# A change to a kernel

A Trainium2 kernel in raw Bass. Each change is traced through the code before it is run; then its result is given, and at the end why.

## The inputs

From the reference program:

~~~python
kernel_name = 'mk_perceiver_d1_seqx_r4_9be328'
~~~

The reference program's inputs, by name, type and shape:

~~~text
x: float32 [16, 64, 256]
ctx_1024: float32 [16, 1601, 256]
L0_xattn_Wq: float32 [256, 256]
L0_xattn_bq: float32 [256]
L0_xattn_Wk: float32 [256, 256]
L0_xattn_bk: float32 [256]
L0_xattn_Wv: float32 [256, 256]
L0_xattn_bv: float32 [256]
L0_xattn_Wo: float32 [256, 256]
L0_xattn_bo: float32 [256]
L0_attn_Wqkv: float32 [256, 768]
L0_attn_bqkv: float32 [768]
L0_attn_Wout: float32 [256, 256]
L0_attn_bout: float32 [256]
L0_ffn_wg: float32 [256, 8]
L0_ffn_W: float32 [8, 256, 256]
L0_ffn_b: float32 [8, 256]
~~~

## The kernel

This version passes the check below. Parts that the changes do not touch are left out, as marked.

~~~python
import numpy as np
import concourse.bass as bass
from concourse import mybir
from contextlib import ExitStack
P = 128
D = 256
KT = D // P
HEADS = 16
DH = D // HEADS
B = 16
SQ = 64
SK = 1601
NCH = -(-SK // P)
SKP = SK + SK % 2
LAST = SK - (NCH - 1) * P
HP = HEADS // 2
TILES = B * SQ // P
E = 8
CAP = B * SQ // E
EPS = 1e-5
VW = 66
OW = 65
NPAR = 4
NSB = 3
C_ID, C_TRI, C_MASK, C_J, C_DESC, C_ROPE = 0, 128, 256, 264, 266, 274
NCONST = C_ROPE + 2 * DH
NPIECE = -(-SK // 512)
KUNITS = KT * NPIECE
VUNITS = -(-NCH // 2)
MUNITS = HP * NPIECE
NF = KUNITS + VUNITS + MUNITS + 2
F_V, F_M, F_S = KUNITS, KUNITS + VUNITS, KUNITS + VUNITS + MUNITS
SLOTS = [list(range(2 * k, 2 * k + 2)) for k in range(4)]
_m = F_M
for _k in range(4, NCH):
    _take = 3 if _k < 8 else 4
    SLOTS.append(([F_V + _k - 4] if _k - 4 < VUNITS else []) + list(range(_m, _m + _take)))
    _m += _take
SLOTS[-1] += [F_S, F_S + 1]
GPS_CHUNKS = [7, 8, 9, 10, 11, 12]
DVE_CHUNKS = [k for k in range(NCH) if k not in GPS_CHUNKS]
def piece(n):
    return n * 512, min(512, SK - n * 512)
def keys_of(k):
    return k * P, (P if k < NCH - 1 else LAST)
ONES2 = float(np.array([0x3F803F80], np.uint32).view(np.float32)[0])
class Step:
    def __init__(self, i, u):
        self.i, self.u, self.par = i, u, u % 2
        self.front = i is not None or u < B
        self.attend = i is not None or 1 <= u <= B
        self.tail = i is not None or u >= 2
    def at(self, n, c):
        return n * self.u + c if self.i is None else self.i * (2 * n) + (n * self.u + c)
    def half(self, c):
        return self.u // 2 + c if self.i is None else self.i + (self.u // 2 + c)
def wait(eng, sem, step, n, c):
    if step.i is None and n * step.u + c <= 0:
        return
    assert n * step.u + c >= 0
    eng.wait_ge(sem, step.at(n, c))
def run_steps(eng, emit, upto, last):
    emit(Step(None, 0))
    emit(Step(None, 1))
    with eng.Fori(0, (upto - 2) // 2) as i:
        emit(Step(i, 2))
        emit(Step(i, 3))
    for u in range(upto, last):
        emit(Step(None, u))
def last_use(k, slots_now, slots_before):
    for j in range(k - 1, -1, -1):
        if slots_now[j] == slots_now[k]:
            return j
    n = len(slots_before)
    for j in range(n - 1, -1, -1):
        if slots_before[j] == slots_now[k]:
            return j - n
    raise ValueError(k)
POS = {f: n for n, f in enumerate(f for slot in SLOTS for f in slot)}
F_BANK = [n % 2 for n in range(NF)]
V_READ = POS[F_M - 1] + 1
S_BANK = [h % NSB for h in range(2 * NCH)]
P_SLOT = [[(k + par) % NPAR for k in range(NCH)] for par in range(2)]
F_PREV = [last_use(f, F_BANK, F_BANK) for f in range(NF)]
S_PREV = [last_use(h, S_BANK, S_BANK) for h in range(2 * NCH)]
P_PREV = [[last_use(k, P_SLOT[par], P_SLOT[1 - par]) for k in range(NCH)] for par in range(2)]
def build(nc, x, ctxT, wqT, wkT, wvT, bqk, woT, wqkv, wout, brows, wg, weT, be, consts, out):
    f32, bf16 = mybir.dt.float32, mybir.dt.bfloat16
    ALU, ACT, AX = mybir.AluOpType, mybir.ActivationFunctionType, mybir.AxisListType
    ctx = ExitStack()
    with ctx:
        def sb(name, shape, dt=f32):
            return ctx.enter_context(nc.sbuf_tensor(name, shape, dt))
        def sem(name):
            return ctx.enter_context(nc.semaphore(name))
# ... lines 96 to 100 left out
        ones_f = sb("ones_f", [P, P])
        half_neg = sb("half_neg", [P, TILES])
        x_all = sb("x_all", [P, TILES * D])
        att_all = sb("att_all", [P, TILES * D])
        cbuf = [sb(f"cbuf{p}", [P, KT, SK]) for p in range(2)]
        clow = [sb(f"clow{p}", [P, KT, SK], bf16) for p in range(2)]
# ... lines 107 to 136 left out
        q_dram = [nc.dram_tensor(f"q_parts{n}", [B, P, KT, P], bf16, kind="Internal").ap() for n in range(2)]
        st0 = sb("st0", [P, TILES, 6])
        mv0 = sb("mv0", [P, TILES, 2])
        ve0 = sb("ve0", [P, TILES])
        rs0 = sb("rs0", [P, TILES])
        wo_sb = sb("wo_sb", [P, KT, D])
        wqkv_sb = sb("wqkv_sb", [P, KT, 3 * D])
# ... lines 144 to 153 left out
        h1, att2 = room[:, 5120:5376], room[:, 5376:5632]
        att_b, xb = room[:, 5632:5888], room[:, 5888:6144]
        room1 = kstack[1][:, :, :].rearrange("p a n -> p (a n)").bitcast(f32)
        x1, x2, x2b, h2, y = (room1[:, n * D:(n + 1) * D] for n in range(5))
# ... lines 158 to 161 left out
        stats, mv, ve, rs = sb("stats", [P, 2, 6]), sb("mv", [P, 2, 2]), sb("ve", [P, 2]), sb("rs", [P, 2])
        lg, ex, eq, mask, keep, wgt, cum = (sb(n, [P, E]) for n in ("lg", "ex", "eq", "mask", "keep", "wgt", "cum"))
        one1 = sb("one1", [P, 6])
        wT = sb("wT", [E, P])
        ps_front = ctx.enter_context(nc.psum_tensor("ps_front", [P, 2, 512], f32))
        ps_score = ctx.enter_context(nc.psum_tensor("ps_score", [P, NSB, 512], f32))
        ps_out = ctx.enter_context(nc.psum_tensor("ps_out", [P, 2, 512], f32))
        ps_tile = ctx.enter_context(nc.psum_tensor("ps_tile", [P, 512], f32))
        ld_x, ld_c, ld_w, ld_wq, ld_b, ld_t, ld_e = (
            sem(n) for n in ("ld_x", "ld_c", "ld_w", "ld_wq", "ld_b", "ld_t", "ld_e"))
        ones_set, chain0, ve0_rdy, rs0_rdy = (sem(n) for n in ("ones_set", "chain0", "ve0_rdy", "rs0_rdy"))
        fills_set = sem("fills_set")
        h0_rdy, h0T_ps, h0T_rdy, q_ps, q_rdy, qbd_rdy, q_sent, w_rdy = (
            sem(n) for n in ("h0_rdy", "h0T_ps", "h0T_rdy", "q_ps", "q_rdy", "qbd_rdy", "q_sent", "w_rdy"))
# ... lines 176 to 182 left out
        plow_dve, plow_gps = sem("plow_dve"), sem("plow_gps")
        out_copied, out_summed, att_done = sem("out_copied"), sem("out_summed"), sem("att_done")
        ev = {n: sem("t_" + n) for n in (
            "att_b", "attT_ps", "attT", "o_ps", "xb", "x1", "st1", "ag1", "ve1", "rs1",
            "h1", "h1T_ps", "h1T", "qk_ps", "qk", "v_ps", "v", "rotA", "rotB", "rot",
            "rT_ps", "rT", "kbd", "s_ps0", "s_ps1", "smax0", "smax1", "sub0", "sub1", "sexp",
            "ssum", "srec", "pT_ps0", "pT_ps1", "pT0", "pT1", "pv_ps", "att2", "att2T_ps", "att2T",
            "w_ps", "x1b", "x2", "st2", "ag2", "ve2", "rs2", "h2", "h2T_ps", "h2T",
            "lg_ps", "lg", "lmax", "lneg", "eqd", "eqm", "mask", "ex", "gate", "loc_ps",
            "keep", "cum", "wgt", "wT_ps", "wT", "b_ps", "y0", "y", "out",
            "e_ps0", "e_ps1", "e_ps2", "e_ps3")}
        y_step = sem("t_y_step")
        block = ctx.enter_context(nc.Block())
        def c_high(par, k, n0, n):
            return cbuf[par][:, k, :].bitcast(bf16)[:, 2 * n0 + 1:2 * (n0 + n):2]
        def p_high(slot, c0, n):
            return prob[slot][:, :].bitcast(bf16)[:, 2 * c0 + 1:2 * (c0 + n):2]
        @block.sync
        def _(sp):
            sp.dma_start(x_all[:, :].rearrange("p (t d) -> p t d", t=TILES),
                         x.rearrange("(t p) d -> p t d", p=P)).then_inc(ld_x, 16)
            sp.dma_start(wq_sb, wqT.rearrange("(k p) n -> p k n", p=P)).then_inc(ld_wq, 16)
            sp.dma_start(cbuf[0][:, :, :], ctxT[0].rearrange("(k p) n -> p k n", p=P)).then_inc(c_loaded[0], 16)
            def steps(step):
                par = step.par
                now, nxt = step.at(1, 0), step.at(1, 2)
                wait(sp, score_done, step, 2 * NCH, -2 * NCH)
                sp.wait_ge(q_sent, 32)
                for g, n in enumerate((0, 0, 1)):
                    src = q_dram[n][bass.ds(now, 1)] if step.i is not None else q_dram[n][step.u:step.u + 1]
                    for r in range(4):
                        sp.dma_start(qstack[par][32 * g:32 * g + 32, :, :]
                                     .rearrange("p (t r) c -> p r t c", r=4)[:, r],
                                     src[0, 32 * r:32 * r + 32]).then_inc(q_loaded, 16)
                for t in range(KT):
                    wait(sp, front_free, step, NF, NPIECE * (t + 1))
                    for g, src in enumerate((khigh, klow, khigh)):
                        for r in range(4):
                            sp.dma_start(kstack[par][32 * g:32 * g + 32, 4 * t + r, 0:SK],
                                         src[32 * r:32 * r + 32, t, :]).then_inc(k_stacked[t], 16)
                if step.i is not None or step.u + 2 < B:
                    wait(sp, front_done, step, NF, V_READ)
                    src = ctxT[nxt] if step.i is None else ctxT[bass.ds(nxt, 1)][0]
                    sp.dma_start(cbuf[par][:, :, :], src.rearrange("(k p) n -> p k n", p=P))\
                        .then_inc(c_loaded[par], 16)
            sp.wait_ge(q_ps, 4)
            sp.dma_start(cbuf[1][:, :, :], ctxT[1].rearrange("(k p) n -> p k n", p=P)).then_inc(c_loaded[1], 16)
            sp.wait_ge(qbd_rdy, 4)
            sp.dma_start(q_dram[0].rearrange("b p t c -> p b t c"), qbd_hi).then_inc(q_sent, 16)
            sp.dma_start(q_dram[1].rearrange("b p t c -> p b t c"), qbd_lo).then_inc(q_sent, 16)
            sp.wait_ge(q_sent, 32)
            run_steps(sp, steps, B - 2, B)
            sp.wait_ge(front_done, NF * (B - 1) + V_READ)
            for k in range(KT):
                sp.dma_start(we_sb[k].rearrange("p (e n) -> p e n", e=E),
                             weT.rearrange("e (k p) n -> k p e n", p=P)[k]).then_inc(ld_e, 16)
            with sp.Fori(0, TILES) as tile:
                row = sp.snap(tile * P)
                sp.wait_ge(ev["y"], tile + 1)
                sp.wait_ge(ld_x, 16)
                sp.dma_start(out[bass.ds(row, P), :], y[:, :]).then_inc(ev["out"], 16)
            sp.wait_ge(ev["out"], 16 * TILES)
        @block.gpsimd
        def _(pool):
            nc.gpsimd.memset(ones_f[:, :], 1.0).then_inc(ones_set, 1)
            nc.gpsimd.memset(half_neg[:, :], -0.5).then_inc(ones_set, 1)
            pool.dma_start(cst[:, :], consts).then_inc(ld_c, 16)
            pool.dma_start(w_f[0][:, :, :], wkT.rearrange("(k p) n -> p k n", p=P)).then_inc(ld_w, 16)
            pool.dma_start(w_f[1][:, :, :], wvT.rearrange("(k p) n -> p k n", p=P)).then_inc(ld_w, 16)
            pool.dma_start(bcol[:, :, :], bqk).then_inc(ld_b, 16)
            pool.dma_start(wo_sb[:, :, :], woT.rearrange("(k p) n -> p k n", p=P)).then_inc(ld_t, 16)
            pool.dma_start(wqkv_sb[:, :, :], wqkv.rearrange("(k p) n -> p k n", p=P)).then_inc(ld_t, 16)
            pool.dma_start(wout_sb[:, :, :], wout.rearrange("(k p) n -> p k n", p=P)).then_inc(ld_t, 16)
            pool.dma_start(wg_sb[:, :, :], wg.rearrange("(k p) n -> p k n", p=P)).then_inc(ld_t, 16)
            pool.dma_start(be_sb[:, :], be).then_inc(ld_t, 16)
            pool.dma_start(brow[:, :, :].rearrange("p a n -> p (a n)"), brows.partition_broadcast(P)).then_inc(ld_t, 16)
            pool.wait_ge(ones_set, 2)
            pool.wait_ge(ve0_rdy, 1)
            nc.gpsimd.tensor_tensor(rs0[:, :], ve0[:, :], half_neg[:, :], ALU.pow).then_inc(rs0_rdy, 1)
            def low_context(step, par):
                for k in range(KT):
                    for a, n in ((0, 801), (801, 800)):
                        nc.gpsimd.tensor_tensor(clow[par][:, k, a:a + n], cbuf[par][:, k, a:a + n],
                                                c_high(par, k, a, n), ALU.subtract).then_inc(clow_done, 1)
            pool.wait_ge(c_loaded[0], 16)
            low_context(None, 0)
            def steps(step):
                par = step.par
                if step.i is not None or step.u + 1 < B:
                    pool.wait_ge(c_loaded[1 - par], ctx_value(step))
                    wait(pool, front_done, step, NF, -NF + V_READ)
                    low_context(step, 1 - par)
                if step.attend:
                    b = 1 - par
                    for k in GPS_CHUNKS:
                        _, n = keys_of(k)
                        slot = P_SLOT[b][k]
                        wait(pool, exp_done, step, 2 * NCH, 2 * k + 2 - 2 * NCH)
                        wait(pool, pv_done, step, NCH, P_PREV[b][k] + 1 - NCH)
                        nc.gpsimd.tensor_tensor(plow[slot][0:n, :], prob[slot][0:n, :], p_high(slot, 0, HP * P)[0:n],
                                                ALU.subtract).then_inc(plow_gps, 1)
            def ctx_value(step):
                if step.i is None:
                    return 16 * ((step.u + 1) // 2 + 1)
                return step.i * 16 + 16 * ((step.u + 1) // 2 + 1)
            run_steps(pool, steps, B - 2, B + 2)
            with pool.Fori(0, TILES) as tile:
                for n in range(2):
                    pool.wait_ge(ev[("ve1", "ve2")[n]], tile + 1)
                    nc.gpsimd.tensor_tensor(rs[:, n:n + 1], ve[:, n:n + 1], half_neg[:, 0:1], ALU.pow)\
                        .then_inc(ev[("rs1", "rs2")[n]], 1)
        @block.tensor
        def _(pe):
            pe.wait_ge(ld_c, 16)
            for t in range(TILES):
                pe.wait_ge(h0_rdy, t + 1)
                if t >= 2:
# ... lines 300 to 304 left out
            pe.wait_ge(ld_wq, 16)
            pe.wait_ge(h0T_rdy, TILES)
            for o in range(KT):
                for half in range(2):
                    for k, hT in enumerate((h0T, h0T2)):
                        mm = nc.tensor.matmul(ps_score[:, half, :] if o == 0 else ps_out[:, half, :],
                                              wq_sb[:, k, o * P:(o + 1) * P], hT[:, half * 512:half * 512 + 512],
                                              start=(k == 0), stop=(k == KT - 1))
                    mm.then_inc(q_ps, 1)
            pe.wait_ge(w_rdy, 4)
            def front_unit(step, f):
# ... lines 316 to 318 left out
                if f < F_V:
# ... lines 320 to 322 left out
                    for j, (w, c, k) in enumerate(terms):
                        rhs = clow[par][:, k, n0:n0 + nn] if c else c_high(par, k, n0, nn)
                        mm = nc.tensor.matmul(bank[:, 0:nn], w[0][:, k, t * P:(t + 1) * P], rhs,
                                              start=(j == 0), stop=(j == len(terms) - 1))
                elif f < F_M:
                    for a, c in enumerate(range(2 * (f - F_V), min(2 * (f - F_V) + 2, NCH))):
                        n0, nn = keys_of(c)
                        terms = [(w, hi, k) for k in range(KT) for w, hi in ((w_hi, 1), (w_lo, 1), (w_hi, 0))]
                        for j, (w, hi, k) in enumerate(terms):
                            lhs = c_high(par, k, n0, nn) if hi else clow[par][:, k, n0:n0 + nn]
                            mm = nc.tensor.matmul(bank[0:nn, a * D:(a + 1) * D], lhs, w[1][:, k, :],
                                                  start=(j == 0), stop=(j == len(terms) - 1))
                elif f < F_S:
# ... lines 336 to 340 left out
                    mm = nc.tensor.matmul(bank[:, 0:nn], qstack[par][0:96, hp, :], kstack[par][0:96, hp, n0:n0 + nn],
                                          start=True, stop=True)
                else:
                    wait(pe, shift_ready, step, 1, 1)
                    for j in range(4):
# ... lines 346 to 349 left out
            def score_half(step, h):
                k, e = divmod(h, 2)
                n0, nn = keys_of(k)
                par = 1 - step.par
                wait(pe, exp_done, step, 2 * NCH, S_PREV[h] + 1 - 2 * NCH)
                for j in range(4):
                    hp = 4 * e + j
                    mm = nc.tensor.matmul(ps_score[0:nn, S_BANK[h], j * P:(j + 1) * P],
                                          kstack[par][0:98, hp, n0:n0 + nn], qstack[par][0:98, hp, :],
                                          start=True, stop=True)
                mm.then_inc(score_done, 1)
            def weigh(step, k, back):
                b = (step.par + back) % 2
                n0, nn = keys_of(k)
                slot = P_SLOT[b][k]
                if k in GPS_CHUNKS:
                    wait(pe, plow_gps, step, len(GPS_CHUNKS), GPS_CHUNKS.index(k) + 1 - back * len(GPS_CHUNKS))
                else:
                    wait(pe, plow_dve, step, len(DVE_CHUNKS), DVE_CHUNKS.index(k) + 1 - back * len(DVE_CHUNKS))
                if k == 0:
                    wait(pe, out_copied, step, 1, -back)
                for hp in range(HP):
                    o = ps_out[:, hp // 4, (hp % 4) * OW:(hp % 4 + 1) * OW]
                    for part in range(2):
                        lhs = plow[slot][0:nn, hp * P:(hp + 1) * P] if part else p_high(slot, hp * P, P)[0:nn]
                        mm = nc.tensor.matmul(o, lhs, vstack[b][0:nn, k, hp, 0:OW],
                                              start=(k == 0 and part == 0 and hp % 4 == 0),
                                              stop=(k == NCH - 1 and part == 1 and hp % 4 == 3),
                                              skip_group_check=True)
                mm.then_inc(pv_done, 1)
            def steps(step):
                for k in range(NCH):
                    if k >= 2 and step.attend:
                        weigh(step, k - 2, 1)
                    if k < 2 and step.tail:
                        weigh(step, NCH - 2 + k, 2)
                    if step.attend:
                        if k == 0:
                            if step.i is None and step.u == 1:
                                pe.wait_ge(fills_set, 7)
                            wait(pe, front_free, step, NF, 0)
                        score_half(step, 2 * k)
                        score_half(step, 2 * k + 1)
                    if step.front:
                        if k == 0:
                            pe.wait_ge(c_loaded[step.par], step.half(1) * 16)
                            wait(pe, clow_done, step, 4, 4)
                        for f in SLOTS[k]:
                            front_unit(step, f)
            run_steps(pe, steps, B, B + 2)
            def transposes(src, n, need, free, done, tile):
                pe.wait_ge(ev[need], tile + 1)
                if free is not None:
                    pe.wait_ge(ev[free[0]], tile + free[1])
                for j in range(n):
                    mm = nc.tensor.transpose(ps_tile[:, j * P:(j + 1) * P], src[:, j * P:(j + 1) * P], ident)
                mm.then_inc(ev[done], 1)
            def product(lhsT, rhs, n, need, free, done, tile):
                pe.wait_ge(ev[need], tile + 1)
                if free is not None:
                    pe.wait_ge(ev[free], tile + 1)
                for k in range(KT):
                    mm = nc.tensor.matmul(ps_tile[:, 0:n], lhsT[:, k, :], rhs(k), start=(k == 0), stop=(k == KT - 1))
                mm.then_inc(ev[done], 1)
            pe.wait_ge(ld_t, 16 * 6)
            pe.wait_ge(ld_e, 16 * KT)
            pe.wait_ge(ones_set, 2)
            with pe.Fori(0, TILES) as tile:
                transposes(att_b, 2, "att_b", ("y", 0), "attT_ps", tile)
                product(attT, lambda k: wo_sb[:, k, :], D, "attT", None, "o_ps", tile)
                transposes(h1, 2, "h1", None, "h1T_ps", tile)
                product(h1T, lambda k: wqkv_sb[:, k, 0:2 * D], 2 * D, "h1T", None, "qk_ps", tile)
                product(h1T, lambda k: wqkv_sb[:, k, 2 * D:3 * D], D, "qk", None, "v_ps", tile)
                transposes(rot, 4, "rot", ("v", 1), "rT_ps", tile)
                for g in range(2):
                    pe.wait_ge(ev["kbd"], tile + 1)
                    if g == 1:
                        pe.wait_ge(ev["sub0"], tile + 1)
                    for b in range(2):
                        mm = nc.tensor.matmul(ps_tile[64 * b:64 * b + 64, :], qkT[:, g, 64 * b:64 * b + 64], kbd[:, g, b, :],
                                              start=True, stop=True)
                    mm.then_inc(ev[f"s_ps{g}"], 1)
                for g in range(2):
                    transposes(sc[:, g, :], 4, "sexp", ("sub1", 1) if g == 0 else ("pT0", 1), f"pT_ps{g}", tile)
                pe.wait_ge(ev["pT1"], tile + 1)
                for hp in range(HP):
                    for b in range(2):
                        mm = nc.tensor.matmul(ps_tile[64 * b:64 * b + 64, hp * 32:(hp + 1) * 32],
                                              pT[:, hp, 64 * b:64 * b + 64],
                                              vbd[b][:, hp, :, :].rearrange("p j d -> p (j d)"), start=True, stop=True)
                mm.then_inc(ev["pv_ps"], 1)
                transposes(att2, 2, "att2", None, "att2T_ps", tile)
                product(att2T, lambda k: wout_sb[:, k, :], D, "att2T", None, "w_ps", tile)
                transposes(h2, 2, "h2", None, "h2T_ps", tile)
                product(h2T, lambda k: wg_sb[:, k, :], E, "h2T", None, "lg_ps", tile)
                pe.wait_ge(ev["mask"], tile + 1)
                pe.wait_ge(ev["cum"], tile)
                nc.tensor.matmul(ps_tile[:, 0:E], tri, mask[:, :], start=True, stop=False)
                nc.tensor.matmul(ps_tile[:, 0:E], ones_f[:, :], cum[:, :], start=False, stop=True).then_inc(ev["loc_ps"], 1)
                pe.wait_ge(ev["wgt"], tile + 1)
                nc.tensor.transpose(ps_tile[0:E, 0:P], wgt[:, :], ident).then_inc(ev["wT_ps"], 1)
                pe.wait_ge(ev["wT"], tile + 1)
                nc.tensor.matmul(ps_tile[:, 0:D], wT[:, :], be_sb[:, :], start=True, stop=True).then_inc(ev["b_ps"], 1)
                for n in range(E // 2):
                    if n == 0:
                        pe.wait_ge(ev["y0"], tile + 1)
                    else:
                        pe.wait_ge(y_step, tile * E + 2 * n)
                    for k in range(KT):
                        mm = nc.tensor.matmul(ps_tile[:, :], h2T[:, k, :], we_sb[k][:, 2 * n * D:2 * (n + 1) * D],
                                              start=(k == 0), stop=(k == KT - 1))
                    mm.then_inc(ev[f"e_ps{n}"], 1)
        @block.scalar
        def _(act):
            for t in range(TILES):
                act.wait_ge(h0T_ps, t + 1)
                for k, hT in enumerate((h0T, h0T2)):
                    cp = nc.scalar.copy(hT[:, t * P:(t + 1) * P], ps_front[:, t % 2, k * P:(k + 1) * P])
                cp.then_inc(h0T_rdy, 1)
            def steps(step):
                par = step.par
                for k in range(NCH):
                    if k == 2 and step.tail:
                        wait(act, pv_done, step, NCH, -NCH)
                        wait(act, att_done, step, 2, -4)
                        nc.scalar.copy(osb2[:, :, :], ps_out[:, :, 0:4 * OW]).then_inc(out_copied, 1)
                    if step.attend:
                        b = 1 - par
                        _, nn = keys_of(k)
                        slot = P_SLOT[b][k]
                        for e in range(2):
                            h = 2 * k + e
                            wait(act, score_done, step, 2 * NCH, h + 1 - 2 * NCH)
                            if e == 0:
                                wait(act, pv_done, step, NCH, P_PREV[b][k] + 1 - NCH)
                            nc.scalar.activation(prob[slot][0:nn, e * 512:e * 512 + 512],
                                                 ps_score[0:nn, S_BANK[h], :], ACT.Exp).then_inc(exp_done, 1)
                    if step.front:
                        for f in SLOTS[k]:
                            if f >= F_M and f < F_S:
                                continue
                            wait(act, front_done, step, NF, POS[f] + 1)
                            bank = ps_front[:, F_BANK[POS[f]], :]
                            if f < F_V:
                                t, n = divmod(f, NPIECE)
                                n0, nn = piece(n)
                                if n == 0:
                                    wait(act, k_stacked[t], step, 192, 0)
                                nc.scalar.activation(khigh[:, t, n0:n0 + nn], bank[:, 0:nn], ACT.Identity,
                                                     bias=bcol[:, 1, t:t + 1]).then_inc(high_done, 1)
                            elif f < F_M:
                                c0 = 2 * (f - F_V)
                                nch = min(2, NCH - c0)
                                rows = P if c0 + nch < NCH else LAST
                                if f == F_V:
                                    wait(act, pv_done, step, NCH, -NCH)
                                nc.scalar.copy(vstack[par][0:rows, c0:c0 + nch, :, 0:32],
                                               bank[0:rows, 0:nch * D].rearrange("p (c h d) -> p c h d", c=nch, h=HP))\
                                    .then_inc(high_done, 1)
                            else:
                                h0_ = 4 * (f - F_S)
                                nc.scalar.copy(qstack[par][96:98, h0_:h0_ + 4, :],
                                               bank[96:98, :].rearrange("p (h c) -> p h c", h=4)).then_inc(front_free, 1)
            run_steps(act, steps, B, B + 2)
            def evacuate(dst, n, need, done, tile):
                act.wait_ge(ev[need], tile + 1)
                nc.scalar.copy(dst, ps_tile[:, 0:n]).then_inc(ev[done], 1)
            flat = lambda a: a[:, :, :].rearrange("p a b -> p (a b)")
            with act.Fori(0, TILES) as tile:
                evacuate(flat(attT), D, "attT_ps", "attT", tile)
                evacuate(flat(h1T), D, "h1T_ps", "h1T", tile)
                evacuate(flat(qkT), 2 * D, "rT_ps", "rT", tile)
                for g in range(2):
                    act.wait_ge(ev[f"sub{g}"], tile + 1)
                    nc.scalar.activation(sc[:, g, :], sc[:, g, :], ACT.Exp).then_inc(ev["sexp"], 1) if g == 1 else \
                        nc.scalar.activation(sc[:, g, :], sc[:, g, :], ACT.Exp)
                for g in range(2):
                    evacuate(flat(pT)[:, g * 512:(g + 1) * 512], 512, f"pT_ps{g}", f"pT{g}", tile)
                evacuate(flat(att2T), D, "att2T_ps", "att2T", tile)
                evacuate(flat(h2T), D, "h2T_ps", "h2T", tile)
                act.wait_ge(ev["lneg"], tile + 1)
                nc.scalar.activation(ex[:, :], lg[:, :], ACT.Exp, bias=one1[:, 1:2], accum_out=one1[:, 2:3])\
                    .then_inc(ev["ex"], 1)
                act.wait_ge(ev["wT_ps"], tile + 1)
                nc.scalar.copy(wT[:, :], ps_tile[0:E, 0:P]).then_inc(ev["wT"], 1)
        @block.vector
        def _(dve):
            count = [0]
            def link(ins):
                count[0] += 1
                ins.then_inc(chain0, 1)
                dve.wait_ge(chain0, count[0])
            nc.vector.memset(kstack[0][96:98, :, :].rearrange("p a n -> p (a n)").bitcast(f32), ONES2).then_inc(fills_set, 1)
            for p in range(2):
                nc.vector.memset(vstack[p][:, :, :, 64:66], 1.0).then_inc(fills_set, 1)
            dve.wait_ge(ld_x, 16)
            for t in range(TILES):
                st = nc.vector.bn_stats(st0[:, t, :], x_all[:, t * D:(t + 1) * D])
            link(st)
            for t in range(TILES):
                ag = nc.vector.bn_aggr(mv0[:, t, :], st0[:, t, :])
            link(ag)
# ... lines 552 to 556 left out
            dve.wait_ge(rs0_rdy, 1)
            for t in range(TILES):
                if t >= 4:
                    dve.wait_ge(h0T_ps, t - 3)
                nc.vector.tensor_scalar(h0[:, t % 4, :], x_all[:, t * D:(t + 1) * D], mv0[:, t, 0:1], rs0[:, t:t + 1],
                                        ALU.subtract, ALU.mult).then_inc(h0_rdy, 1)
            dve.wait_ge(ld_w, 32)
            for n in range(2):
                nc.vector.tensor_copy(w_hi[n][:, :, :], w_f[n][:, :, :]).then_inc(w_rdy, 1)
            dve.wait_ge(w_rdy, 2)
            for n in range(2):
                nc.vector.tensor_tensor(w_lo[n][:, :, :], w_f[n][:, :, :], w_hi[n][:, :, :], ALU.subtract)\
                    .then_inc(w_rdy, 1)
            for o in range(KT):
                for half in range(2):
                    dve.wait_ge(q_ps, 2 * o + half + 1)
                    last = nc.vector.tensor_scalar(
                        qT[o][:, half * 512:half * 512 + 512], ps_score[:, half, :] if o == 0 else ps_out[:, half, :],
                        DH ** -0.5, bq4[:, o:o + 1], ALU.mult, ALU.add)
            link(last)
            for o in range(KT):
                last = nc.vector.tensor_copy(qhi[o][:, :], qT[o][:, :])
            link(last)
            for o in range(KT):
                last = nc.vector.tensor_tensor(qlo[o][:, :], qT[o][:, :], qhi[o][:, :], ALU.subtract)
            link(last)
            for o in range(KT):
                for src, dst in ((qhi[o], qbd_hi), (qlo[o], qbd_lo)):
                    for j in range(2):
                        last = nc.vector.tensor_scalar(dst[:, :, o, j * SQ:(j + 1) * SQ],
                                                       src[:, :].rearrange("p (b q) -> p b q", b=B), jmask[:, j:j + 1], None,
                                                       ALU.mult)
                    last.then_inc(qbd_rdy, 1)
            dve.wait_ge(q_sent, 32)
            nc.vector.memset(kstack[1][96:98, :, :].rearrange("p a n -> p (a n)").bitcast(f32), ONES2).then_inc(fills_set, 1)
            nc.vector.memset(cum[:, :], 0.0).then_inc(fills_set, 1)
            for b in range(2):
                nc.vector.memset(vbd[b][:, :, :, :], 0.0).then_inc(fills_set, 1)
            def low_prob(step, k):
                b = 1 - step.par
                _, nn = keys_of(k)
                slot = P_SLOT[b][k]
                wait(dve, exp_done, step, 2 * NCH, 2 * k + 2 - 2 * NCH)
                wait(dve, pv_done, step, NCH, P_PREV[b][k] + 1 - NCH)
                nc.vector.tensor_tensor(plow[slot][0:nn, :], prob[slot][0:nn, :], p_high(slot, 0, HP * P)[0:nn],
                                        ALU.subtract).then_inc(plow_dve, 1)
            def steps(step):
                par = step.par
                for k in range(NCH):
                    if step.attend and k >= 1 and k - 1 in DVE_CHUNKS:
                        low_prob(step, k - 1)
                    if k == 3 and step.tail:
                        wait(dve, out_copied, step, 1, -1)
                        nc.vector.reciprocal(orec[:, :], osb[:, :, 64])
                        nc.vector.tensor_tensor(osum[:, :, :], osb[:, :, 0:32], osb[:, :, 32:64], ALU.add)\
                            .then_inc(out_summed, 1)
                        wait(dve, out_summed, step, 1, -1)
                        col = step.half(-1) * D
                        rows = slice(64 * par, 64 * par + 64)
                        for j in range(2):
                            half = slice(64 * j, 64 * j + 64)
                            dst = att_all[rows, bass.ds(col, D)] if step.i is not None else att_all[rows, col:col + D]
                            nc.vector.tensor_tensor(
                                dst.rearrange("p (h j d) -> p h j d", h=HP, j=2)[:, :, j, :],
                                osum[half, :, j * DH:(j + 1) * DH],
                                orec[half, :].unsqueeze(2).to_broadcast([64, HP, DH]), ALU.mult).then_inc(att_done, 1)
                    if step.front:
                        for f in SLOTS[k]:
# ... lines 625 to 637 left out
                            elif f < F_M:
                                c0 = 2 * (f - F_V)
                                nch = min(2, NCH - c0)
                                rows = P if c0 + nch < NCH else LAST
                                v = vstack[par][0:rows, c0:c0 + nch, :, :]
                                nc.vector.tensor_tensor(v[:, :, :, 32:64],
# ... lines 644 to 659 left out
            def tt(out_, a, b, op, done, tile, need=(), back=False):
                for n in need:
                    dve.wait_ge(ev[n], tile + 1)
                nc.vector.tensor_tensor(out_, a, b, op).then_inc(ev[done], 1)
            def normalise(n, src, dst, src_ev, tile, between):
                a = n + 1
                dve.wait_ge(ev[src_ev], tile + 1)
                nc.vector.bn_stats(stats[:, n, :], src[:, :]).then_inc(ev[f"st{a}"], 1)
                dve.wait_ge(ev[f"st{a}"], tile + 1)
                between()
                nc.vector.bn_aggr(mv[:, n, :], stats[:, n, :]).then_inc(ev[f"ag{a}"], 1)
                dve.wait_ge(ev[f"ag{a}"], tile + 1)
                nc.vector.tensor_scalar_add(ve[:, n:n + 1], mv[:, n, 1:2], EPS).then_inc(ev[f"ve{a}"], 1)
                dve.wait_ge(ev[f"rs{a}"], tile + 1)
                nc.vector.tensor_scalar(dst[:, :], src[:, :], mv[:, n, 0:1], rs[:, n:n + 1], ALU.subtract, ALU.mult)\
                    .then_inc(ev[f"h{a}"], 1)
            dve.wait_ge(ld_t, 16 * 6)
            dve.wait_ge(att_done, 2 * B)
            with dve.Fori(0, TILES) as tile:
                col = tile * D
                tt(att_b[:, :], att_all[:, bass.ds(col, D)], brow[:, 0, :], ALU.add, "att_b", tile)
                tt(xb[:, :], x_all[:, bass.ds(col, D)], brow[:, 1, :], ALU.add, "xb", tile)
                tt(x1[:, :], ps_tile[:, 0:D], xb[:, :], ALU.add, "x1", tile, ("o_ps", "xb"))
# ... lines 683 to 698 left out
                for a in range(2):
                    part = rot[:, a * D:(a + 1) * D].rearrange("p (h d) -> p h d", d=DH)
                    tab = rope[:, a * DH:(a + 1) * DH].unsqueeze(1).to_broadcast([P, HEADS, DH])
                    last = nc.vector.tensor_tensor(part, part, tab, ALU.mult)
                last.then_inc(ev["rot"], 1)
                dve.wait_ge(ev["rT"], tile + 1)
                for g in range(2):
                    for b in range(2):
                        last = nc.vector.tensor_tensor(
                            kbd[:, g, b, :].rearrange("p (h k) -> p h k", h=8),
                            qkT[:, 2 + g, 64 * b:64 * b + 64].unsqueeze(1).to_broadcast([P, 8, SQ]),
                            mask8.unsqueeze(2).to_broadcast([P, 8, SQ]), ALU.mult)
                last.then_inc(ev["kbd"], 1)
                for g in range(2):
# ... lines 713 to 715 left out
                    tt(sc[:, g, :].rearrange("p (h k) -> p h k", h=8), sview,
                       smax[:, 8 * g:8 * g + 8].unsqueeze(2).to_broadcast([P, 8, SQ]), ALU.subtract, f"sub{g}", tile,
                       (f"smax{g}",))
                dve.wait_ge(ev["sexp"], tile + 1)
                nc.vector.reduce_sum(ssum[:, :], sc[:, :, :].rearrange("p g (h k) -> p (g h) k", h=8), AX.X)\
                    .then_inc(ev["ssum"], 1)
                dve.wait_ge(ev["ssum"], tile + 1)
                nc.vector.reciprocal(srec[:, :], ssum[:, :]).then_inc(ev["srec"], 1)
                tt(att2[:, :].rearrange("p (h d) -> p h d", d=DH), ps_tile[:, 0:D].rearrange("p (h d) -> p h d", d=DH),
                   srec[:, :].unsqueeze(2).to_broadcast([P, HEADS, DH]), ALU.mult, "att2", tile, ("pv_ps", "srec"))
                tt(x2[:, :], ps_tile[:, 0:D], x2b[:, :], ALU.add, "x2", tile, ("w_ps", "x1b"))
                normalise(1, x2, h2, "x2", tile, lambda: nc.vector.tensor_copy(one1[:, 0:1], x2[:, 0:1]))
                dve.wait_ge(ev["lg_ps"], tile + 1)
                nc.vector.tensor_copy(lg[:, :], ps_tile[:, 0:E]).then_inc(ev["lg"], 1)
                dve.wait_ge(ev["lg"], tile + 1)
                nc.vector.reduce_max(one1[:, 0:1], lg[:, :], AX.X).then_inc(ev["lmax"], 1)
                dve.wait_ge(ev["lmax"], tile + 1)
                nc.vector.tensor_scalar_mul(one1[:, 1:2], one1[:, 0:1], -1.0).then_inc(ev["lneg"], 1)
                nc.vector.scalar_tensor_tensor(eq[:, :], lg[:, :], one1[:, 0:1], desc, ALU.is_equal, ALU.mult)\
                    .then_inc(ev["eqd"], 1)
                dve.wait_ge(ev["eqd"], tile + 1)
                nc.vector.reduce_max(one1[:, 3:4], eq[:, :], AX.X).then_inc(ev["eqm"], 1)
                dve.wait_ge(ev["eqm"], tile + 1)
                nc.vector.tensor_scalar(mask[:, :], desc, one1[:, 3:4], None, ALU.is_equal).then_inc(ev["mask"], 1)
                dve.wait_ge(ev["ex"], tile + 1)
                nc.vector.reciprocal(one1[:, 4:5], one1[:, 2:3]).then_inc(ev["gate"], 1)
                dve.wait_ge(ev["loc_ps"], tile + 1)
                dve.wait_ge(ev["mask"], tile + 1)
                nc.vector.scalar_tensor_tensor(keep[:, :], ps_tile[:, 0:E], float(CAP), mask[:, :], ALU.is_lt, ALU.mult)\
                    .then_inc(ev["keep"], 1)
                tt(cum[:, :], cum[:, :], mask[:, :], ALU.add, "cum", tile)
                dve.wait_ge(ev["keep"], tile + 1)
                dve.wait_ge(ev["gate"], tile + 1)
                nc.vector.tensor_scalar(wgt[:, :], keep[:, :], one1[:, 4:5], None, ALU.mult).then_inc(ev["wgt"], 1)
                dve.wait_ge(ev["out"], tile * 16)
                tt(y[:, :], ps_tile[:, 0:D], x2[:, :], ALU.add, "y0", tile, ("b_ps",))
                dve.wait_ge(ev["y0"], tile + 1)
                for n in range(E):
                    if n % 2 == 0:
                        dve.wait_ge(ev[f"e_ps{n // 2}"], tile + 1)
                    if n:
                        dve.wait_ge(y_step, tile * E + n)
                    last = nc.vector.scalar_tensor_tensor(y[:, :], ps_tile[:, (n % 2) * D:(n % 2 + 1) * D], wgt[:, n:n + 1],
                                                          y[:, :], ALU.mult, ALU.add).then_inc(y_step, 1)
                dve.wait_ge(y_step, tile * E + E)
                nc.vector.tensor_copy(one1[:, 5:6], y[:, 0:1]).then_inc(ev["y"], 1)
_INS = ["x", "ctxT", "wqT", "wkT", "wvT", "bqk", "woT", "wqkv", "wout", "brows", "wg", "weT", "be", "consts"]
def shape_constants():
    c = np.zeros((P, NCONST), np.float32)
    p = np.arange(P)
    c[:, C_ID:C_ID + P] = np.eye(P)
    c[:, C_TRI:C_TRI + P] = p[:, None] < p[None, :]
    c[:, C_MASK:C_MASK + 8] = (p[:, None] // DH) == np.arange(8)[None, :]
    c[:, C_J:C_J + 2] = (p[:, None] // DH % 2) == np.arange(2)[None, :]
    c[:, C_DESC:C_DESC + E] = E - np.arange(E)
    theta = np.float32(10000.0) ** (-np.arange(0, DH, 2, dtype=np.float32) / np.float32(DH))
    freqs = (p % SQ).astype(np.float32)[:, None] * theta[None, :]
    table = np.concatenate([np.sin(freqs), np.cos(freqs)], axis=-1).astype(np.float32)
    c[:, C_ROPE:C_ROPE + DH] = table * np.float32(DH ** -0.5)
    c[:, C_ROPE + DH:] = table
    return c
def kernel(**inputs):
    import numpy as _np
    import concourse.bacc as _bacc
    from concourse import mybir as _mybir
    from concourse.bass_utils import run_bass_kernel_spmd as _run
    a = {k: _np.asarray(v) for k, v in inputs.items()}
    t = lambda v, *axes: _np.ascontiguousarray(_np.transpose(v, axes))
    arrays = {
# ... lines 785 to 789 left out
        "wqkv": a["L0_attn_Wqkv"], "wout": a["L0_attn_Wout"],
        "wg": a["L0_ffn_wg"], "weT": t(a["L0_ffn_W"], 0, 2, 1), "be": a["L0_ffn_b"], "consts": shape_constants(),
        "bqk": t(_np.stack([a["L0_xattn_bq"], a["L0_xattn_bk"]]).reshape(2, KT, P), 2, 0, 1),
        "brows": _np.concatenate([a["L0_xattn_bv"], a["L0_xattn_bo"], a["L0_attn_bqkv"], a["L0_attn_bout"]]),
    }
    nc = _bacc.Bacc("TRN2", target_bir_lowering=False, num_devices=1)
    args, ins = [], {}
    for name in _INS:
        v = _np.ascontiguousarray(arrays[name])
        ins[f"in_{name}"] = v
        args.append(nc.dram_tensor(f"in_{name}", v.shape, _mybir.dt.from_np(v.dtype), kind="ExternalInput").ap())
    args.append(nc.dram_tensor("out_0", (B * SQ, D), _mybir.dt.float32, kind="ExternalOutput").ap())
# ... lines 802 to 805 left out
~~~

## The check

Each version is built for the chip and then run in the instruction-level simulator with its race detector on. The run must end, and the outputs must be finite and agree with the reference within bounds. A version can fail by a data race, a semaphore race, a deadlock, NaN or inf, wrong values, a read of memory that it has not written, or a refusal by the build. The simulator fills memory that was never written with NaN and refuses most reads of bytes that still belong to an earlier tile. The race detector takes semaphore waits and drains, with what follows from them, as order. Queue order serves between TensorE's matmuls and transposes, except in the row-tile case below; on another engine it does not order a compute instruction's write after an earlier compute instruction's read, whatever the distance. It also counts as data races, when nothing orders them, two engines on one PSUM bank and 32-partition quadrant, reads included; two matmuls from different row tiles of one tiling mode into one bank and quadrant; and two Pool instructions in which different Q7 cores both read or both write the same 16 partitions, the cores being counted from each operand's start partition. A wait on an engine's compute instruction covers its earlier compute instructions. Most reads of SBUF or PSUM bytes last written under another tensor's name are refused, padding included.

## Change 1, to the kernel above

~~~diff
--- before.py
+++ after.py
@@ -57,7 +57,7 @@
 def wait(eng, sem, step, n, c):
     if step.i is None and n * step.u + c <= 0:
         return
-    assert n * step.u + c >= 0
+    assert n * step.u + c > 0
     eng.wait_ge(sem, step.at(n, c))
 def run_steps(eng, emit, upto, last):
     emit(Step(None, 0))
@@ -236,12 +236,13 @@
             for k in range(KT):
                 sp.dma_start(we_sb[k].rearrange("p (e n) -> p e n", e=E),
                              weT.rearrange("e (k p) n -> k p e n", p=P)[k]).then_inc(ld_e, 16)
+            sp.dma_start(y[0:1, 0:D], brows[0:D].unsqueeze(0)).then_inc(ev["out"], 16)
             with sp.Fori(0, TILES) as tile:
                 row = sp.snap(tile * P)
                 sp.wait_ge(ev["y"], tile + 1)
                 sp.wait_ge(ld_x, 16)
                 sp.dma_start(out[bass.ds(row, P), :], y[:, :]).then_inc(ev["out"], 16)
-            sp.wait_ge(ev["out"], 16 * TILES)
+            sp.wait_ge(ev["out"], 16 * TILES + 16)
         @block.gpsimd
         def _(pool):
             nc.gpsimd.memset(ones_f[:, :], 1.0).then_inc(ones_set, 1)
@@ -386,7 +387,7 @@
                     if step.attend:
                         if k == 0:
                             if step.i is None and step.u == 1:
-                                pe.wait_ge(fills_set, 7)
+                                pe.wait_ge(fills_set, 6)
                             wait(pe, front_free, step, NF, 0)
                         score_half(step, 2 * k)
                         score_half(step, 2 * k + 1)
@@ -415,7 +416,7 @@
             pe.wait_ge(ld_e, 16 * KT)
             pe.wait_ge(ones_set, 2)
             with pe.Fori(0, TILES) as tile:
-                transposes(att_b, 2, "att_b", ("y", 0), "attT_ps", tile)
+                transposes(att_b, 2, "att_b", None, "attT_ps", tile)
                 product(attT, lambda k: wo_sb[:, k, :], D, "attT", None, "o_ps", tile)
                 transposes(h1, 2, "h1", None, "h1T_ps", tile)
                 product(h1T, lambda k: wqkv_sb[:, k, 0:2 * D], 2 * D, "h1T", None, "qk_ps", tile)
@@ -443,7 +444,7 @@
                 transposes(h2, 2, "h2", None, "h2T_ps", tile)
                 product(h2T, lambda k: wg_sb[:, k, :], E, "h2T", None, "lg_ps", tile)
                 pe.wait_ge(ev["mask"], tile + 1)
-                pe.wait_ge(ev["cum"], tile)
+                pe.wait_ge(ev["cum"], tile + 1)
                 nc.tensor.matmul(ps_tile[:, 0:E], tri, mask[:, :], start=True, stop=False)
                 nc.tensor.matmul(ps_tile[:, 0:E], ones_f[:, :], cum[:, :], start=False, stop=True).then_inc(ev["loc_ps"], 1)
                 pe.wait_ge(ev["wgt"], tile + 1)
@@ -471,7 +472,6 @@
                 for k in range(NCH):
                     if k == 2 and step.tail:
                         wait(act, pv_done, step, NCH, -NCH)
-                        wait(act, att_done, step, 2, -4)
                         nc.scalar.copy(osb2[:, :, :], ps_out[:, :, 0:4 * OW]).then_inc(out_copied, 1)
                     if step.attend:
                         b = 1 - par
@@ -589,7 +589,7 @@
                     last.then_inc(qbd_rdy, 1)
             dve.wait_ge(q_sent, 32)
             nc.vector.memset(kstack[1][96:98, :, :].rearrange("p a n -> p (a n)").bitcast(f32), ONES2).then_inc(fills_set, 1)
-            nc.vector.memset(cum[:, :], 0.0).then_inc(fills_set, 1)
+            nc.vector.memset(cum[:, :], 0.0).then_inc(ev["cum"], 1)
             for b in range(2):
                 nc.vector.memset(vbd[b][:, :, :, :], 0.0).then_inc(fills_set, 1)
             def low_prob(step, k):
@@ -747,7 +747,7 @@
                 dve.wait_ge(ev["keep"], tile + 1)
                 dve.wait_ge(ev["gate"], tile + 1)
                 nc.vector.tensor_scalar(wgt[:, :], keep[:, :], one1[:, 4:5], None, ALU.mult).then_inc(ev["wgt"], 1)
-                dve.wait_ge(ev["out"], tile * 16)
+                dve.wait_ge(ev["out"], tile * 16 + 16)
                 tt(y[:, :], ps_tile[:, 0:D], x2[:, :], ALU.add, "y0", tile, ("b_ps",))
                 dve.wait_ge(ev["y0"], tile + 1)
                 for n in range(E):
~~~

### Trace

1. The diff, hunk by hunk.
- `wait`: the assert goes from `>= 0` to `> 0`; it acts at build time on looped steps (u = 2 and 3).
- sync: a new DMA `y[0:1, 0:D] <- brows[0:D]` adds 16 to `ev["out"]`, placed after the `we_sb` loads; the final wait becomes 16·8+16 = 144.
- tensor: `fills_set` 7 becomes 6.
- tensor: the first transposes of a tile lose their wait on `ev["y"]`; bank `ps_tile`.
- tensor: the `ev["cum"]` wait goes from `tile` to `tile + 1`.
- scalar: the `att_done` wait before the copy into `osb2` goes.
- vector: the `cum` memset now increments `ev["cum"]`.
- vector: the `ev["out"]` wait becomes `tile * 16 + 16`.

2. Assert. Does a printed looped wait evaluate to exactly zero at u = 2? With NCH = 13, `att_done, 2, -4` gave 0, and that wait is removed. `out_copied, 1, -back` is reached only for chunk 0, which `weigh(step, k - 2, 1)` calls, giving 1; back = 2 covers chunks 11 and 12 only. `pv_done, NCH, -NCH` gives 13. `pv_done, P_PREV + 1 - 13` gives 14 + P_PREV, with P_PREV a few below zero at worst. `exp_done, S_PREV + 1 - 26` gives 27 + S_PREV, and S_PREV is a few below zero at worst. The `plow_gps` wait with back 2 gives index + 1, so 5 or 6. `out_summed` gives 1, and `k_stacked` 384. No printed call trips it. Left-out lines in `front_unit` and in the vector `steps` may hold more calls, which cannot be judged.

3. New DMA, operands. `brows` is a concatenation of bias vectors, one-dimensional, so `brows[0:D].unsqueeze(0)` is [1, 256] fp32; `y[0:1, 0:D]` is [1, 256] fp32. Both are legal for a DMA from SP, with no cast.

4. New DMA, bytes. `room1` is `kstack[1]` flattened and bitcast to fp32, and `y` is `n = 4` in `room1[:, n * D:(n + 1) * D]`: fp32 words 1024..1279, or bf16 elements 2048..2559, of each partition. A `kstack` row per head pair is SKP = 1602 elements, so the range lies in hp = 1 (elements 1602..3203), columns 446..957, on partition 0. These are stacked key values of batches of parity 1.

5. Who still reads those bytes when the DMA goes out? The last batch of parity 1 is 15. Its front is step 15, and its scores run in step 16, where `par = 1 - step.par` is 1. There `score_half` reads `kstack[par][0:98, hp, n0:n0 + nn]`. For e = 0, j = 1 the head pair is 1; chunks 3 to 7 cover columns 384..1023, so they read the range on partition 0.

6. What holds SP? After `run_steps(sp, steps, B - 2, B)` it has `sp.wait_ge(front_done, NF * (B - 1) + V_READ)`. KUNITS = 8, VUNITS = 7, MUNITS = 32, NF = 49. V_READ is POS[F_M - 1] + 1, and unit F_M - 1 sits first in slot k = 10. So the wait is met in slot 10 of step 15, before any score of step 16. SP's other waits in step 15 are `score_done` at 26·15 - 26 = 364 and `front_free`; step 16's scores raise `score_done` from 390 to 416. The `we_sb` DMAs that follow carry no waits. Nothing makes SP wait for 416, nor for `att_done`.

7. Could the tensor engine be ordered after the DMA instead? Its only increment is `ev["out"]`, which the vector engine awaits in the tile loop, far past step 16. No tensor wait in `steps` names it. So the write on partition 0 and the matmul reads of step 16, chunks 3 to 7, are unordered both ways. The Trainium skill's DMA page gives the completion semaphore as the ordering an author has, and none is used between these two. The original code touched `y` only from the vector engine after `att_done >= 2 * B`, which lies past all scores. This is a data race on every schedule.

8. Effect on values, if it ran on. The write can land just after slot 10 of step 15, replacing keys of batch 15 with bias words read as bf16 halves. The scores would be damaged, possibly with NaN patterns; the race stands first.

9. `fills_set`. Increments: `kstack[0]` 1, `vstack` 2, `kstack[1]` 1, `vbd` 2, total 6. The wait for 6 can be met and covers every one left.

10. `ev["cum"]`. The memset makes it 1. Tile 0 waits for 1, tile 4 for 5 (memset plus four adds), tile 7 for 8. The add of a tile comes after `loc_ps`, so no later increment substitutes. The matmul read of `cum` is ordered after its writer, without a cycle.

11. Transposes without `ev["y"]`. Do tile t's last vector reads of `ps_tile` precede the transposes of tile t+1? The vector engine waits `y_step >= tile * E + E` after its eight reads and only then issues the `att_b` add of the next tile. The tensor engine waits `ev["att_b"] >= tile + 1`. That chain closes the bank.

12. `att_done` removed. The copy into `osb2` at step u, k = 2, must follow the vector reads of `osb` at step u-1, k = 3. In step u-1 the vector engine issues `low_prob` for chunks 3 to 6 after those reads, adding to `plow_dve`; `weigh` awaits them, and its later matmuls raise `pv_done` to 13(u-1), which scalar awaits. For u = 3 that is 26; for u = 17 it is 208, with step 16 still attending. A wait on an engine's compute instruction covers its earlier compute instructions, so this closes.

13. `ev["out"]`. Tile 0 waits for 16 (the new DMA), tile 3 for 64, the end for 144 = 16·9. The output DMA of tile 0 needs `ev["y"]`, which follows the wait for 16, so the two DMAs never share a wait. No deadlock and no semaphore race arises here.

14. Weighing. The semaphore renumbering and the two dropped waits hold. The added DMA into `y`, aliased onto `kstack[1]`, is unordered with the step 16 score matmuls, a fault certain on every schedule; damaged values would be its consequence. The forecast is a data race.

Verdict before the run: it fails with a data race (chance of passing: 4 in 100).

### Result

The version failed with a data race.

~~~text
RaceCondition: Single-core race (core 0)
READ(kstack1) without proper synchronization with prior op WRITE(kstack1) that updates t_out to 16, but this READ only waited on t_out >= 0. The prior op is SDMA packets on HWDGE queue of SP (qSPDynamicHW) engines 0 (#598 on engine 0).
Prior Instruction I-387 :  SP DMACopy out=[dt.float32@kstack1_set+1024:[[6408, 1], [1, 256]]] in=[dt.float32@in_brows_set:[[256, 1], [1, 256]]] queue=qSPDynamicHW mode=Copy oob_is_err=True cce_op=AluOpType.bypass single_packet=False ant_dge_precooked=True  update:S[t_out]+=16
Current Instruction I-3101 :  PE Matmult out=[dt.float32@ps_score_set+128:[[1536, 128], [1, 128]]] in=[dt.bfloat16@qstack1_set+128:[[1024, 98], [1, 128]], dt.bfloat16@kstack1_set+1986:[[12816, 98], [1, 128]]] start_tensor_calc=True stop_tensor_calc=True tile_size=(128, 128) tile_position=(0, 0) 
~~~

## Trying a fix

Steps 4 to 7 found it: I-387 is the SP DMA that raises t_out to 16, and I-3101, the PE score matmul, reads kstack1 waiting only for t_out >= 0. SP needs score_done at 2 * NCH * B = 416 just before that DMA; the we_sb loads may stay early.

~~~diff
--- before.py
+++ after.py
@@ -237,4 +237,5 @@
                 sp.dma_start(we_sb[k].rearrange("p (e n) -> p e n", e=E),
                              weT.rearrange("e (k p) n -> k p e n", p=P)[k]).then_inc(ld_e, 16)
+            sp.wait_ge(score_done, 2 * NCH * B)
             sp.dma_start(y[0:1, 0:D], brows[0:D].unsqueeze(0)).then_inc(ev["out"], 16)
             with sp.Fori(0, TILES) as tile:
~~~

Each of steps 1 to 16 adds 26 to score_done, so 416 is its final value and follows every matmul of those steps that reads kstack[1]. The tensor steps need nothing that SP issues after this wait, so no cycle forms. The vector engine still awaits ev["out"] at 16 before writing y. The remaining risk is a second fault hidden behind the first, most likely around the removed att_done wait, though its replacement chain through plow_dve and pv_done appears closed. Chance of passing: 92 in 100.

The patched version passed the check.

The run confirms that the added wait closes the race and that no second fault lay behind it, near `att_done` or elsewhere; the patched version was not run on a chip. The patch cures the fault and keeps the whole change. Its bound is later than these bytes need: the last overlapping read, chunk 7 with e = 0, brings `score_done` to 390 + 15 = 405, so 405 would cover these bytes, and 416 is the simpler bound.

## Why change 1 failed

The Trainium skill's DMA page says that DMA engines do not wait on semaphores: any wait happens on the issuing sequencer before dispatch. So SP itself had to await the last reader of the bytes under `y`. Before the change, the writes to `y` came from the vector engine after `att_done >= 2 * B`, past all scores. A chip would be harmed too: live keys can be overwritten (not run).

The trace in hindsight. The forecast of a data race was right. Steps 4 to 7 decided it, and the reported matmul lies in the chunks 3 to 7 that step 5 named. Step 7 is false in "touched `y` only from the vector engine": SP's output DMA reads `y[:, :]` as well, after `ev["y"]`. Step 13 is false in "the two DMAs never share a wait": tile 1's wait for 32 counts the new DMA and the output DMA of tile 0. What holds is that the second is issued only after the first has completed, so no semaphore race follows. Step 6's list of SP's waits in step 15 leaves out `sp.wait_ge(q_sent, 32)`, which was already met before the steps and orders nothing here. Step 2 left unseen waits in `front_unit` and the vector `steps` open; the patched version keeps the stricter assert and builds, so none trips it. It also keeps the edits of steps 9 to 13, which the check accepts together. Step 8's damaged values were not run.

To carry over. When a DMA is added into a buffer that is a view of another tensor, work out its bytes in the owner and check that the issuing engine's waits and drains, with what follows from them, place the DMA after the last read and the last write of those bytes by compute instructions that must come first.
